# A change to a kernel

A Trainium2 kernel in raw Bass. Each change is traced through the code before it is run; then its result is given, and at the end why.

## The inputs

From the reference program:

~~~python
kernel_name = 'mk_seq_postln_d1_jaxref_r8_e10f01'
~~~

The reference program's inputs, by name, type and shape:

~~~text
L0_attn_x: float32 [8, 512, 128]
L0_attn_Wq: float32 [128, 128]
L0_attn_bq: float32 [128]
L0_attn_Wk: float32 [128, 128]
L0_attn_bk: float32 [128]
L0_attn_Wv: float32 [128, 128]
L0_attn_bv: float32 [128]
L0_attn_Wo: float32 [128, 128]
L0_attn_bo: float32 [128]
L0_attn_phase_modulators: float32 [16, 16]
L0_attn_interference_weights: float32 [16]
L0_ffn_index_b: int32 [256]
L0_ffn_index_t: int32 [256]
L0_ffn_sw1: float32 [64, 128]
L0_ffn_sb1: float32 [64]
L0_ffn_sw2: float32 [64, 128]
L0_ffn_sb2: float32 [64]
L0_ffn_sw3: float32 [128, 64]
L0_ffn_sb3: float32 [128]
L0_ffn_s_ln_g: float32 [64]
L0_ffn_s_ln_b: float32 [64]
L0_ffn_sg_w: float32 [1, 128]
L0_ffn_sg_b: float32 [1]
L0_ffn_eg_w: float32 [8, 128]
L0_ffn_eg_b: float32 [8]
L0_ffn_exp_bias: float32 [8]
L0_ffn_ew1: float32 [8, 64, 128]
L0_ffn_eb1: float32 [8, 64]
L0_ffn_ew2: float32 [8, 64, 128]
L0_ffn_eb2: float32 [8, 64]
L0_ffn_ew3: float32 [8, 128, 64]
L0_ffn_eb3: float32 [8, 128]
L0_ffn_sel_ln_g: float32 [64]
L0_ffn_sel_ln_b: float32 [64]
~~~

## The kernel

This version passes the check below. Parts that the changes do not touch are left out, as marked.

~~~python
from contextlib import ExitStack
import numpy as np
import concourse.bass as bass
from concourse import mybir
ALU = mybir.AluOpType
ACT = mybir.ActivationFunctionType
AX = mybir.AxisListType
F32 = mybir.dt.float32
F32R = mybir.dt.float32r
I32 = mybir.dt.int32
I16 = mybir.dt.int16
BF16 = mybir.dt.bfloat16
P = 128
B, S, E = 8, 512, 128
H, D = 16, 8
W = 16
HID = 64
EXPERTS = 8
M = 256
NB = 4
NG = B // NB
T = S // P
GT = NB * T
NT = B * T
UNITS = NG * H
L = 32
SCALE = float(1.0 / np.sqrt(D))
# ... lines 28 to 32 left out
SLOTS = 3
W_GROUPS = [(0, 3), (3, 3), (6, 3), (9, 3), (12, 3), (15, 1)]
WA = W - 1
X_COLS = NB * S
SHARED_B = 2
ACT_LAST = T * X_COLS - (NB - SHARED_B) * S
PIECES = T + 1
LOG2_E = float(np.log2(np.e))
# ... lines 41 to 55 left out
NWG = len(W_GROUPS)
GROUP_AT = [0, 1, 2, 3, 5, 4]
FIRST_OF = {w0: g for g, (w0, n) in enumerate(W_GROUPS)}
LAST_OF = {w0 + n - 1: g for g, (w0, n) in enumerate(W_GROUPS)}
# ... lines 60 to 67 left out
A = D + 1
VPAD = (SLOTS - 1) * A
LOOP_TILES, LOOP_CHUNKS = 2, GT // 2
# ... lines 71 to 80 left out
FF_EXP_STEP = 19
def postln_kernel(nc, a):
    with ExitStack() as ctx:
# ... lines 84 to 87 left out
        x_group = sb("x_group", [P, NB * S])
        comb = sb("comb", [P, NT, E])
        s_t = sb("s_t", [P, 2, T * NB * S])
        x_rows = s_t[:, 1, 0:NT * E].rearrange("p (j e) -> p j e", e=E)
        probs = sb("probs", [P, 2, T * NB * S])
        weighted = sb("weighted", [P, SLOTS, GT * D])
        summed = sb("summed", [P, SLOTS, GT * D])
        o_sb = sb("o_sb", [P, 2, S])
        q_t = sb("q_t", [P, S])
        k_t = sb("k_t", [P, S])
        v_t = sb("v_t", [P, S])
        m_pad = sb("m_pad", [P, T, P])
        v_pad = sb("v_pad", [P, 2, GT, A + 2 * VPAD])
        r_z = sb("r_z", [P, GT * SLOTS])
        x_y = sb("x_y", [P, X_COLS])
        x_p = sb("x_p", [P, X_COLS])
        x_next = x_p[:]
        x_2k = sb("x_2k", [P, X_COLS], BF16)
        x_n = x_2k[:].bitcast(I16)
        c2_last = sb("c2_last", [P, 2, H])
        ln_one = sb("ln_one", [P, 1])
        ident = sb("ident", [P, P])
        w_qkv = sb("w_qkv", [P, 3, E])
        b_qkv = sb("b_qkv", [P, 3, H])
        w_head = sb("w_head", [P, 2, 3, L])
        b_head = sb("b_head", [P, 2, 3])
        c2 = sb("c2", [P, W, H])
# ... lines 115 to 117 left out
        pm = probs[:, 1, 0:4 * W * H].rearrange("p (k n) -> p k n", k=4)
        w_o = sb("w_o", [P, E])
        sw12 = comb[:, NT - 1, :]
        sw12_t = sb("sw12_t", [P, 2 * HID])
        sw3 = comb[:, NT - 3:NT - 1, :].rearrange("p a (c h) -> p a c h", h=HID)
        sw3_t = sb("sw3_t", [P, 2, P])
# ... lines 124 to 142 left out
        loop_chunk = new_chunk(LOOP_TILES, from_loop_memory)
# ... lines 144 to 176 left out
        order = sb("order", [P, EXPERTS])
# ... lines 178 to 181 left out
        ones = bound[:, 0:P]
        w_sq = bound[:, P:3 * P]
        b_sq = bound[:, 3 * P:5 * P].rearrange("p (i e) -> p i e", i=2)
        by_head = bound[:, 5 * P:5 * P + 2 * H].rearrange("p (i h) -> p i h", i=2)
        w_sums = bound[:, 6 * P:8 * P]
        b_rows = bound[:, 8 * P:11 * P].rearrange("p (i e) -> p i e", i=3)
        b_own = bound[:, 11 * P:14 * P].rearrange("p (i e) -> p i e", i=3)
        row_dim = bound[:, 14 * P:14 * P + D]
        no_dim = bound[:, 15 * P:15 * P + 1]
        x_squares = probs[:, 0, 0:NT * E].rearrange("p (j e) -> p j e", e=E)
        wave = [probs[:, i // 4, (i % 4) * NB * S:(i % 4 + 1) * NB * S].rearrange("p (b k) -> p b k", b=NB) for i in range(8)]
        cos_small = x_y[:, P:P + 3 * NB].rearrange("p (i b) -> p i b", i=3)
        psum = ctx.enter_context(nc.psum_tensor("psum", [P, 8, S], F32))
        prep = psum[:, 0:4, :]
        o_ps = [psum[:, 4, :], psum[:, 5, :]]
        ot_ps = psum[:, 6, :].rearrange("p (j l) -> p j l", l=L)
# ... lines 198 to 206 stand in the diff
                 "qa_ready st_done st_copied exp_done pv_done o_copied ot_done rz_done norm_done sum_done comb_done chain "
                 "ffw_turned ffw_ready xr_loaded xb_ready cs_ready x1_ready x1_stored y2_ready out_stored "
                 "ff_pe1 ff_pe2 ff_pe3 ff_pe4 ff_pe6 ff_pe7 ff_dve1 ff_dve3 ff_dve4 ff_dve5 ff_dve6 ff_exp "
                 "x1b_ready stats_ready rstd_chain rstd_ready ln_ready x1_act tt_act piece_ready piece_used piece_chain u_act y2_act").split()
        s = {n: sem(n) for n in names}
        x_dram = a["L0_attn_x"].rearrange("b (t p) e -> p (b t) e", p=P)
        out_dram = a["out"].rearrange("b (t p) e -> p (b t) e", p=P)
        x1_dram = a["x1"].rearrange("(j p) e -> p j e", p=P)
        def on_all(ap, n):
            return ap.rearrange("(o n) -> o n", o=1).broadcast_to([P, n])
# ... lines 217 to 220 left out
        def one_way(eng):
            eng.wait_ge(s["flag_ready"], 1)
# ... lines 223 to 233 left out
        def cos_pe(pe):
            with pe.Fori(0, UNITS) as u:
                pe.wait_ge(s["c_staged"], u + 1)
                pe.wait_ge(s["c_free"], u + 1)
                pe.wait_ge(s["xg_loaded"], u // H * 16 + 16)
# ... lines 239 to 279 left out
        def cos_dve(dve):
            with dve.Fori(0, UNITS) as u:
# ... lines 282 to 284 left out
                nc.vector.tensor_scalar(k_t[:], prep[:, 1, :], b_head[:, 0, 1:2], None, ALU.add).then_inc(s["c_qkv"], 1)
                dve.wait_ge(s["c_vturned"], u + 1)
                nc.vector.tensor_copy(v_pad[:, 0, :, VPAD:VPAD + A].rearrange("p (b t) e -> p t b e", b=NB),
                                      prep[:, 3, :].rearrange("p (t b l) -> p t b l", t=T, b=NB)[:, :, :, 0:A]).then_inc(s["c_v"], 1)
                for qt in range(T):
# ... lines 290 to 293 left out
                    with dve.Fori(0, W) as w:
# ... lines 295 to 306 left out
                        nc.vector.tensor_scalar(wave[1], wave[1], float(np.pi), None, ALU.min).then_inc(s["c_angle"], 1)
                        dve.wait_ge(s["c_cos"], t1)
                        link(nc.vector.tensor_tensor(wave[2], wave[2], wave[0], ALU.mult))
                        nc.vector.tensor_reduce(cos_small[:, 0, :], wave[2], AX.X, ALU.max, negate=True).then_inc(s["c_max"], 1)
# ... lines 311 to 319 left out
                    nc.vector.tensor_copy(cos_small[:, 2, 0:1], cos_small[:, 1, 0:1]).then_inc(s["c_sum"], 1)
                    dve.wait_ge(s["c_turned"], n1)
                    nc.vector.tensor_copy(wave[5], psum[:, 4:8, :]).then_inc(s["c_copied"], 1)
                    dve.wait_ge(s["c_out"], n1)
                    g, h = u // H, u % H
                    nc.vector.tensor_copy(
                        comb[:, bass.ds(g * GT + qt, NB, T), bass.ds(h * D, D)],
                        prep[:, 0, 0:NB * D].rearrange("p (b d) -> p b d", d=D)).then_inc(s["c_tile"], 1)
                dve.wait_ge(s["c_tile"], u * T + T)
                nc.vector.tensor_copy(cos_small[:, 2, 0:1], cos_small[:, 1, 0:1]).then_inc(s["comb_done"], 1)
                nc.vector.tensor_copy(cos_small[:, 2, 1:2], cos_small[:, 1, 1:2]).then_inc(s["c_free"], 1)
# ... lines 331 to 339 stand in the diff
                    .then_inc(s["i_loaded"], 16)
            sp.wait_ge(s["sw3_zeroed"], 1)
            for dst, name in ((w_o[:], "L0_attn_Wo"), (sw12[0:HID, :], "L0_ffn_sw1"), (sw12[HID:P, :], "L0_ffn_sw2"),
                              (sw3[:, 0, 0, :], "L0_ffn_sw3"), (sw3[:, 1, 1, :], "L0_ffn_sw3")):
                sp.dma_start(dst, a[name]).then_inc(s["ffw_loaded"], 16)
            for i, at, name, n in ((BO, 0, "L0_attn_bo", E), (SB12, 0, "L0_ffn_sb1", HID), (SB12, HID, "L0_ffn_sb2", HID),
                                   (SB3, 0, "L0_ffn_sb3", E), (LN_S, 0, "L0_ffn_s_ln_g", HID), (LN_S, HID, "L0_ffn_s_ln_b", HID),
                                   (LN_X, 0, "L0_ffn_sel_ln_g", HID), (LN_X, HID, "L0_ffn_sel_ln_b", HID)):
                sp.dma_start(rows[:, i, at:at + n], on_all(a[name], n)).then_inc(s["ffw_loaded"], 16)
            sp.wait_ge(s["x_copied"], NT // 4)
            sp.dma_start(a["x_next"], x_next).then_inc(s["xn_stored"], 16)
            sp.wait_ge(s["xn_stored"], 16)
            fast = one_way(sp)
            with sp.If(fast == 1):
                sp.wait_ge(s["proj_done"], H)
                sp.dma_start(x_group[:], a["x_next"]).then_inc(s["xg_loaded"], 16)
            with sp.Else():
                sp.wait_ge(s["c_proj"], H)
                sp.dma_start(x_group[:], a["x_next"]).then_inc(s["xg_loaded"], 16)
            with sp.Fori(0, LOOP_CHUNKS) as k:
                tile = bass.ds(k * LOOP_TILES, LOOP_TILES)
                sp.dma_start(loop_chunk.xr, x_dram[:, tile, :]).then_inc(s["xr_loaded"], 16)
                sp.wait_ge(s["x1_ready"], k + 1)
                sp.dma_start(x1_dram[:, tile, :], loop_chunk.x1).then_inc(s["x1_stored"], 16)
                sp.wait_ge(s["y2_ready"], k + 2)
                sp.dma_start(out_dram[:, tile, :], loop_chunk.y).then_inc(s["out_stored"], 16)
            with sp.If(fast == 1):
                sp.wait_ge(s["proj_done"], UNITS)
                sp.dma_start(x_bo, x_dram[:, GT:NT, :]).then_inc(s["xr_loaded"], 16)
            with sp.Else():
                sp.wait_ge(s["c_proj"], UNITS)
                sp.dma_start(x_bo, x_dram[:, GT:NT, :]).then_inc(s["xr_loaded"], 16)
            sp.wait_ge(s["e_zeroed"], 1)
            for dst, src in ((ew[:, 0, :, :], a["L0_ffn_ew1"].rearrange("(c e) h d -> (e h) c d", c=EC)),
# ... lines 374 to 381 left out
                sp.dma_start(dst, src).then_inc(s["e_loaded"], 16)
            for ready, act_ready, dram, src, stored in (("x1_ready", "x1_act", x1_dram, rest.x1, "x1_stored"),
                                                        ("y2_ready", "y2_act", out_dram, rest.y, "out_stored")):
                n = HALF * TAIL_TILES
                sp.wait_ge(s[ready], LOOP_CHUNKS + HALF + (1 if ready == "y2_ready" else 0))
                sp.dma_start(dram[:, GT:GT + n, :], src[:, 0:n, :]).then_inc(s[stored], 16)
                sp.wait_ge(s[act_ready], TAIL_CHUNKS - HALF)
                sp.dma_start(dram[:, GT + n:NT, :], src[:, n:GT, :]).then_inc(s[stored], 16)
            sp.wait_ge(s["x1_stored"], ALL_STORED)
            sp.wait_ge(s["out_stored"], ALL_STORED)
        @block.gpsimd
        def _(pool):
            nc.gpsimd.memset(ident[:], 0.0).then_inc(s["masks_zeroed"], 1)
            nc.gpsimd.memset(minus_half[:], -0.5)
            nc.gpsimd.memset(quarter[:], 0.25)
            nc.gpsimd.memset(w_head[:], 0.0).then_inc(s["masks_zeroed"], 1)
            pool.wait_ge(s["masks_zeroed"], 2)
            nc.gpsimd.affine_select(out=ident[:], in_=ident[:], compare_op=ALU.not_equal, fill=1.0, base=0,
                                    pattern=[[-1, P]], channel_multiplier=1).then_inc(s["masks_ready"], 1)
            def stage(n, p, done=s["staged"]):
                h = n % H
                nc.gpsimd.tensor_copy(w_head[:, p, :, 0:D], w_qkv[:, :, bass.ds(h * D, D)])
                if done is s["c_staged"]:
                    nc.gpsimd.tensor_copy(c2_head[:, p, :], c2[:, :, bass.ds(h, 1)])
                nc.gpsimd.tensor_copy(b_head[:, p, :], b_qkv[:, :, bass.ds(h, 1)]).then_inc(done, 1)
            def rstd_pool(k, norm):
                ch, n, base = loop_chunk, k * NORMS + norm + 1, (k * NORMS + norm) * 4
                var, y, t = ch.var, ch.rstd, ch.nt
# ... lines 410 to 413 left out
                nc.gpsimd.tensor_tensor(var, sq_e, sq_o, ALU.add).then_inc(s["rstd_chain"], 1)
# ... lines 415 to 417 left out
                nc.gpsimd.tensor_scalar(var, var, 1.0 / (HID if norm == 1 else E), EPS, ALU.mult, ALU.add).then_inc(s["rstd_chain"], 1)
# ... lines 419 to 421 left out
                nc.gpsimd.tensor_tensor(var, var, t, ALU.add).then_inc(s["rstd_chain"], 1)
                pool.wait_ge(s["rstd_chain"], base + 4)
                nc.gpsimd.tensor_tensor(y, var, minus_half[:], ALU.pow).then_inc(s["rstd_ready"], 1)
            def add_rows(ch, k, loaded):
                pool.wait_ge(s["xr_loaded"], loaded)
                nc.gpsimd.tensor_tensor(ch.xb, ch.xr, rows[:, BO:BO + 1, :].broadcast_to([P, ch.k, E]), ALU.add) \
                    .then_inc(s["xb_ready"], 1)
            def add_sb3(ch, k, ready=None):
                pool.wait_ge(*(ready or (s["x1_ready"], k + 1)))
# ... lines 431 to 439 stand in the diff
            fast = one_way(pool)
            with pool.If(fast == 1):
                for g in range(NG):
                    if g == 1:
                        pool.wait_ge(s["ffw_loaded"], 16 * 13)
                    with pool.Fori(g * H // 2, (g + 1) * H // 2) as i:
                        for half in range(2):
                            pool.wait_ge(s["exp_done"], (i * 2 + half) * WA + 1)
                            stage(i * 2 + half + 1, 1 - half)
                            if g == 1 and half == 0:
                                k = i - H // 2
                                pool.wait_ge(s["comb_done"], H)
                                pool.wait_ge(s["y2_ready"], k + 1)
                                nc.gpsimd.tensor_copy(comb_chunk, comb[:, bass.ds(k * LOOP_TILES, LOOP_TILES), :]) \
                                    .then_inc(s["cs_ready"], 1)
                                add_rows(loop_chunk, k, k * 16 + 16)
                                rstd_pool(k, 0)
                                add_sb3(loop_chunk, k)
                            if g == 1 and half == 1:
                                rstd_pool(i - H // 2, 1)
# ... lines 460 to 466 stand in the diff
                pool.wait_ge(s["ffw_loaded"], 16 * 13)
                with pool.Fori(0, LOOP_CHUNKS) as k:
                    pool.wait_ge(s["c_free"], UNITS + 1)
                    pool.wait_ge(s["y2_ready"], k + 1)
                    nc.gpsimd.tensor_copy(comb_chunk, comb[:, bass.ds(k * LOOP_TILES, LOOP_TILES), :]) \
                        .then_inc(s["cs_ready"], 1)
                    add_rows(loop_chunk, k, k * 16 + 16)
# ... lines 474 to 478 left out
            nc.gpsimd.tensor_tensor(x_bo, x_bo, rows[:, BO:BO + 1, :].broadcast_to([P, GT, E]), ALU.add).then_inc(s["xb_ready"], 1)
            pool.wait_ge(s["i_ready"], 1)
            pool.wait_ge(s["x1_stored"], ALL_STORED)
# ... lines 482 to 487 left out
            pool.wait_ge(s["out_stored"], ALL_STORED)
            for j in range(MT):
                pool.indirect_dma_start(a["out"].rearrange("b t e -> (b t) e"), bass.IndirectOffsetOnAxis(index[:, 2, j:j + 1], 0),
                                        moe.y[:, j, :], None).then_inc(s["scattered"], 16)
            pool.wait_ge(s["scattered"], 16 * MT)
        @block.scalar
        def _(act):
            act.dma_start(pm[:, 0, :], on_all(a["L0_attn_phase_modulators"].rearrange("w h -> (w h)"), W * H)) \
                .then_inc(s["pm_loaded"], 16)
# ... lines 497 to 538 stand in the diff
                    exp_of_h(loop_chunk, k)
            def copy_tile(stage, c, done, n=TAIL_TILES):
                ch, k, t0 = chunk_of(c)
                act.wait_ge(s[f"ff_pe{stage}"], k + 1)
                nc.scalar.activation(ch.tt[:, 0:n, :].rearrange("p k e -> p (k e)"), tail_bank(stage, c)[:, 0:n * E], ACT.Copy) \
                    .then_inc(s[done], 1)
            def scale_tiles(src, dst, chunks, done):
                for c in chunks:
                    for j in range(c * TAIL_TILES, (c + 1) * TAIL_TILES):
                        last = nc.scalar.activation(dst[:, j, :], src[:, j, :], ACT.Identity, bias=tail.shift[:, j, :],
                                                    scale=tail.rstd[:, j, :])
# ... lines 550 to 555 left out
            nc.scalar.activation(gate_t, psum[:, 3, 0:G], ACT.Copy).then_inc(s["ew_ready"], 1)
# ... lines 557 to 563 left out
            nc.scalar.activation(gates, gates, ACT.Exp, scale=-1.0).then_inc(s["m_act"], 1)
            act.wait_ge(s["m_dve"], 3)
            nc.scalar.activation(moe.e, moe.h[:, :, 0:HID], ACT.Exp, scale=-1.0).then_inc(s["m_act"], 1)
            act.wait_ge(s["m_dve"], 4)
            nc.scalar.activation(pair, pair, ACT.Exp).then_inc(s["m_act"], 1)
# ... lines 569 to 574 left out
        def piece_dve(dve, n, op, u, p, h):
# ... lines 576 to 578 left out
            scale = c2_last[:, w - (WA - 1), h:h + 1]
            at, y, t = x_n[:, 0:cols], x_y[:, 0:cols], x_p[:, 0:cols]
            if op == 0:
                dve.wait_ge(s["piece_ready"], piece + 1)
                nc.vector.tensor_scalar(at, scores, scale, LOWEST_Y, ALU.mult, ALU.max).then_inc(s["piece_chain"], 1)
# ... lines 584 to 590 left out
            if op == 3:
                dve.wait_ge(s["piece_used"], piece + 1)
# ... lines 593 to 606 left out
        def piece_pe(pe, n, u):
            pe.wait_ge(s["piece_ready"], u * PIECES + (n + 2))
            if n == 0:
                pe.wait_ge(s["o_copied"], max(u * NWG + 1, 2))
            wg, kt = (NWG - 1, n) if n < T else (LAST_OF[WA - 1], T - 1)
            c0 = VPAD if n < T else VPAD - A * SLOT_OF[WA - 1]
            for b in range(NB) if n < T else range(SHARED_B, NB):
                at = b * S if n < T else (b - SHARED_B) * S
                last = nc.tensor.matmul(products_of(u, wg)[L * b:L * b + SLOTS * A, :],
# ... lines 616 to 638 stand in the diff
                for b in range(NB):
                    last = nc.tensor.matmul(banks(qt)[:, b, :], q_t[L * b:L * b + D, qt * P:(qt + 1) * P],
# ... lines 641 to 658 stand in the diff
                    last = nc.tensor.matmul(banks(kt)[:, b, :], k_t[L * b:L * b + R_AUG, kt * P:(kt + 1) * P],
                                            q_t[L * b:L * b + R_AUG, :], start=True, stop=True)
                last.then_inc(s["st_done"], 1)
# ... lines 662 to 668 stand in the diff
                nc.vector.tensor_scalar(k_t[:], prep[:, 1, :], b_head[:, p, 1:2], None, ALU.add).then_inc(s["qkv_ready"], 1)
            if 2 <= step < 2 + T:
                qt = step - 2
                dve.wait_ge(s["scores_done"], n * T + (qt + 1))
                nc.vector.tensor_reduce(m_pad[:, qt, :].rearrange("p (b l) -> p b l", l=L)[:, :, R_M:R_M + 1],
                                        banks(qt), AX.X, ALU.max, negate=True).then_inc(s["max_done"], 1)
            if step == 2 + T:
                dve.wait_ge(s["mrow_done"], n + 1)
                nc.vector.tensor_copy(v_pad[:, p, :, VPAD:VPAD + A].rearrange("p (b t) e -> p t b e", b=NB),
                                      prep[:, 1, :].rearrange("p (t b l) -> p t b l", t=T, b=NB)[:, :, :, 0:A])
                dve.wait_ge(s["qkv_ready"], n + 1)
# ... lines 680 to 690 stand in the diff
            if stage == 1:
                for j in range(ch.k):
                    last = nc.tensor.transpose(tile_of(bank, j), source[:, j, :], ident[:])
                last.then_inc(s["ff_pe1"], 1)
            if stage == 2:
                pe.wait_ge(s["ff_dve1"], k + 1)
                for j in range(ch.k):
                    last = nc.tensor.matmul(tile_of(bank, j), ch.tt[:, j, :], w_o[:], start=True, stop=True)
# ... lines 699 to 729 left out
        def rstd_of(link, ch, n):
            var, y, t = ch.var, ch.rstd, ch.nt
# ... lines 732 to 904 left out
        def tail_dve(dve):
# ... lines 906 to 961 left out
            done = tail.part(0, GT + MT)
            link(tile_stats(done, done.xb))
            rstd_of(link, done, E)
            shifts(done)
            for ch, k in chunks[:HALF]:
                scaled(ch, ch.xb, ch.y).then_inc(s["y2_ready"], 1)
            experts = tail.part(GT, MT)
# ... lines 969 to 998 stand in the diff
                    n1 = v * NWG + (at + 1)
                    pe.wait_ge(s["o_copied"], n1 + 2)
                    pe.wait_ge(s["norm_done"], n1)
                    for qt in range(T):
                        last = nc.tensor.transpose(psum[:, 6, qt * P:(qt + 1) * P],
                                                   o_sb[:, at % 2, qt * P:(qt + 1) * P], ident[:])
                    last.then_inc(s["ot_done"], 1)
                for u in range(UNITS):
                    g, p, k = u // H, u % 2, (u - H) // 2
                    def ff_step(m):
                        if g == 1 and m in FF_STEPS:
# ... lines 1010 to 1012 left out
                            if stage in (1, 6):
                                pe.wait_ge(s["st_copied"], min(u + 1, UNITS - 1) * T + T)
                            ff_pe(pe, stage, loop_chunk, k, ff_bank, comb_chunk)
                    for w in range(WA):
                        for v, n in due(u, w, PRODUCT_STEPS, LAST_PRODUCT_STEPS):
                            piece_pe(pe, n, v)
                        pe.wait_ge(s["exp_done"], u * WA + (w + 1))
                        if w in FIRST_OF:
                            wg = FIRST_OF[w]
                            pe.wait_ge(s["o_copied"], max(u * NWG + (wg + 1 if wg >= 2 else 2 * wg), 2))
# ... lines 1023 to 1031 left out
                        last.then_inc(s["pv_done"], 1)
# ... lines 1033 to 1048 left out
            pe.wait_ge(s["y2_ready"], LOOP_CHUNKS + 1)
# ... lines 1050 to 1059 left out
                    ch, k, t0 = chunk_of(c)
                    ready = {3: (s["x1_act"], c - HALF + 1), 4: (s["tt_act"], c - HALF + 1)}[stage] if stage in (3, 4) and c >= HALF else None
                    ff_pe(pe, stage, ch, k, tail_bank(stage, c), comb[:, t0:t0 + ch.k, :], ready)
            experts_down_pe(pe)
        @block.vector
        def _(dve):
            nc.vector.memset(half_pi[:], float(np.pi / 2))
            nc.vector.memset(ln_one[:], float(np.log(EXP2_ONE))).then_inc(s["piece_ready"], 1)
# ... lines 1068 to 1073 stand in the diff
            dve.wait_ge(s["c2_step"], 1)
            nc.vector.tensor_scalar(pm[:, 1, :], pm[:, 1, :], MAGIC, None, ALU.subtract).then_inc(s["c2_step"], 1)
            dve.wait_ge(s["c2_step"], 2)
            for i, part in enumerate(TWO_PI_PARTS):
                nc.vector.scalar_tensor_tensor(out=pm[:, 0, :], in0=pm[:, 1, :], scalar=-part, in1=pm[:, 0, :],
                                               op0=ALU.mult, op1=ALU.add).then_inc(s["c2_step"], 1)
# ... lines 1080 to 1097 stand in the diff
                                         b_rows.rearrange("p i (h d) -> p i h d", d=D), by_dim, ALU.mult))
# ... lines 1099 to 1110 stand in the diff
                dve.wait_ge(s["r_max"], 1)
                link(nc.vector.scalar_tensor_tensor(out=w_sums, in0=w_sums, scalar=x_sq[:, NT:NT + 1],
                                                    in1=b_sq.rearrange("p i e -> p (i e)"), op0=ALU.mult, op1=ALU.add))
                link(nc.vector.tensor_reduce(by_head, w_sums.rearrange("p (i h d) -> p i h d", i=2, d=D), AX.X, ALU.add))
                link(nc.vector.tensor_tensor(by_head[:, 0, :], by_head[:, 0, :], by_head[:, 1, :], ALU.mult))
                link(nc.vector.tensor_reduce(by_head[:, 1, 0:1], by_head[:, 0, :], AX.X, ALU.max))
# ... lines 1117 to 1154 stand in the diff
                def copy_products(v, at):
                    wg = GROUP_AT[at]
                    if wg == NWG - 1:
                        dve.wait_ge(s["piece_used"], v * PIECES + (T + 1))
                    else:
                        dve.wait_ge(s["pv_done"], v * WA + (sum(W_GROUPS[wg]) + 3))
                        if wg == LAST_OF[WA - 1]:
                            dve.wait_ge(s["piece_used"], v * PIECES + (PIECES + 1))
                    nc.vector.tensor_copy(o_sb[:, at % 2, :], products_of(v, wg)).then_inc(s["o_copied"], 1)
                def weigh(v, at):
# ... lines 1165 to 1169 left out
                    nc.vector.reciprocal(rz, ot[:, :, :, D]).then_inc(s["rz_done"], 1)
                    dve.wait_ge(s["rz_done"], n1 * 2 - 1)
                    nc.vector.tensor_tensor(rz, rz, iw[:, w0:w0 + n].rearrange("p (o r) -> p o r", o=1)
                                            .broadcast_to([P, GT, n]), ALU.mult).then_inc(s["rz_done"], 1)
                    dve.wait_ge(s["rz_done"], n1 * 2)
                    dst = (weighted if at else summed)[:, 0:n, :]
                    dve.wait_ge(s["sum_done"], v * NWG + max(at, 1))
                    nc.vector.tensor_tensor(
                        dst.rearrange("p r (j d) -> p j r d", d=D), ot[:, :, :, 0:D],
                        rz.rearrange("p j (r o) -> p j r o", o=1).broadcast_to([P, GT, n, D]),
                        ALU.mult).then_inc(s["norm_done"], 1)
                    if at:
                        dve.wait_ge(s["norm_done"], n1 + 1)
                        nc.vector.tensor_tensor(summed[:, 0:n, :], summed[:, 0:n, :], dst, ALU.add) \
                            .then_inc(s["sum_done"], 1)
                    if at == NWG - 1:
                        vg, h = v // H, v % H
                        dve.wait_ge(s["sum_done"], v * NWG + NWG)
                        nc.vector.tensor_tensor(weighted[:, 0, :], summed[:, 0, :], summed[:, 1, :], ALU.add) \
                            .then_inc(s["sum_done"], 1)
                        dve.wait_ge(s["sum_done"], v * NWG + (NWG + 1))
# ... lines 1191 to 1231 left out
def kernel(**inputs):
# ... lines 1233 to 1238 left out
    for name in _INS:
        x = _np.ascontiguousarray(inputs[name])
        arrays[f"in_{name}_dram"] = x
        args[name] = nc.dram_tensor(f"in_{name}_dram", x.shape, _mybir.dt.from_np(x.dtype), kind="ExternalInput").ap()
    args["x1"] = nc.dram_tensor("x1_dram", (4096, 128), _mybir.dt.float32, kind="Internal").ap()
    args["x_next"] = nc.dram_tensor("x_next_dram", (128, 2048), _mybir.dt.float32, kind="Internal").ap()
    args["out"] = nc.dram_tensor("out_0_dram", _OUT, _mybir.dt.float32, kind="ExternalOutput").ap()
# ... lines 1246 to 1248 left out
~~~

## The check

Each version is built for the chip and then run in the instruction-level simulator with its race detector on. The run must end, and the outputs must be finite and agree with the reference within bounds. A version can fail by a data race, a semaphore race, a deadlock, NaN or inf, wrong values, a read of memory that it has not written, or a refusal by the build. The simulator fills memory that was never written with NaN and refuses most reads of bytes that still belong to an earlier tile.

## Change 1, to the kernel above

~~~diff
--- before.py
+++ after.py
@@ -198,9 +198,9 @@
         ff_bank = psum[:, 3, :]
         def products_of(v, wg):
             return psum[:, 7, :] if wg == NWG - 1 else o_ps[(v * (NWG - 1) + wg) % 2]
-        names = ("x_loaded x2_loaded sw3_zeroed w_loaded ffw_loaded pm_loaded xg_loaded masks_zeroed b_loaded masks_ready xn_stored "
+        names = ("x_loaded_0 x_loaded_1 x_loaded_2 x_loaded_3 x2_loaded w_staged qk_projected w_summed_copied first_exp sw3_zeroed w_loaded ffw_loaded pm_loaded xg_loaded masks_zeroed b_loaded masks_ready xn_stored "
                  "i_loaded i_ready e_loaded e_zeroed ew_turned ew_ready gathered scattered m_pe m_dve m_act "
-                 "x_squared b_step st_shared  r_ready r_max ones_ready w_summed bound_chain flag_ready "
+                 "x_squared b_step r_ready r_max ones_ready w_summed bound_chain flag_ready "
                  "c_free c_staged c_proj c_qkv c_vturned c_v c_scores c_angle c_cos c_max c_exp c_sum c_turned "
                  "c_copied c_out c_tile c_chain "
                  "c2_step cos_done x_turned x_copied staged proj_done qkv_ready scores_done max_done mrow_done "
@@ -331,9 +331,8 @@
         block = ctx.enter_context(nc.Block())
         @block.sync
         def _(sp):
-            sp.dma_start(x_rows[:, 0:GT, :], x_dram[:, 0:GT, :]).then_inc(s["x_loaded"], 16)
-            for i, name in enumerate(("L0_attn_bq", "L0_attn_bk", "L0_attn_bv")):
-                sp.dma_start(b_rows[:, i, :], on_all(a[name], E)).then_inc(s["b_loaded"], 16)
+            for b in range(NB):
+                sp.dma_start(x_rows[:, b * T:(b + 1) * T, :], x_dram[:, b * T:(b + 1) * T, :]).then_inc(s[f"x_loaded_{b}"], 16)
             sp.dma_start(x_rows[:, GT:NT, :], x_dram[:, GT:NT, :]).then_inc(s["x2_loaded"], 16)
             for i, name in enumerate(("L0_ffn_index_b", "L0_ffn_index_t")):
                 sp.dma_start(index[:, i, :], a[name].rearrange("(j p) -> p j", p=P), allow_slow_non_contiguous=True) \
@@ -431,9 +430,9 @@
                 nc.gpsimd.tensor_tensor(ch.x1b, ch.x1, rows[:, SB3:SB3 + 1, :].broadcast_to([P, ch.k, E]), ALU.add) \
                     .then_inc(s["x1b_ready"], 1)
             pool.wait_ge(s["w_loaded"], 16 * 3)
+            nc.gpsimd.tensor_copy(w_head[:, 0, :, 0:D], w_qkv[:, :, 0:D]).then_inc(s["w_staged"], 1)
             pool.wait_ge(s["b_step"], B_LINKS)
-            pool.wait_ge(s["c2_step"], 7)
-            stage(0, 0)
+            nc.gpsimd.tensor_copy(b_head[:, 0, :], b_qkv[:, :, 0]).then_inc(s["staged"], 1)
             pool.wait_ge(s["r_ready"], 1)
             nc.gpsimd.partition_all_reduce(x_sq[:, NT:NT + 1], x_sq[:, NT:NT + 1], P, bass.bass_isa.ReduceOp.max) \
                 .then_inc(s["r_max"], 1)
@@ -460,7 +459,8 @@
                                 rstd_pool(i - H // 2, 2)
             with pool.Else():
                 pool.wait_ge(s["st_copied"], T)
-                pool.wait_ge(s["st_shared"], T // 2)
+                pool.wait_ge(s["c2_step"], 7)
+                pool.wait_ge(s["exp_done"], 1)
                 with pool.Fori(0, UNITS) as u:
                     pool.wait_ge(s["c_free"], u + 1)
                     stage(u, 0, s["c_staged"])
@@ -497,42 +497,56 @@
             act.dma_start(iw[:], on_all(a["L0_attn_interference_weights"], W)).then_inc(s["pm_loaded"], 16)
             for i, name in enumerate(("L0_attn_Wq", "L0_attn_Wk", "L0_attn_Wv")):
                 act.dma_start(w_qkv[:, i, :], a[name]).then_inc(s["w_loaded"], 16)
+            for i, name in enumerate(("L0_attn_bq", "L0_attn_bk", "L0_attn_bv")):
+                act.dma_start(b_rows[:, i, :], on_all(a[name], E)).then_inc(s["b_loaded"], 16)
             act.wait_ge(s["c2_step"], 6)
             nc.scalar.activation(pm[:, 3, :], pm[:, 2, :], ACT.Sin, bias=half_pi[:, 0:1], scale=-1.0).then_inc(s["cos_done"], 1)
             act.preload_act_table(ACT.Exp)
-            act.wait_ge(s["x_loaded"], 16)
-            act.wait_ge(s["x2_loaded"], 16)
             for j in range(NT):
+                if j < GT and j % T == 0:
+                    act.wait_ge(s[f"x_loaded_{j // T}"], 16)
+                if j == GT:
+                    act.wait_ge(s["x2_loaded"], 16)
                 last = nc.scalar.activation(x_squares[:, j, :], x_rows[:, j, :], ACT.Square, accum_out=x_sq[:, j:j + 1])
             last.then_inc(s["x_squared"], 1)
-            for kt in range(1, T, 2):
+            for b in range(NB):
+                act.wait_ge(s["x_turned"], NB + b + 1)
+                nc.scalar.activation(x_next[:, b * S:(b + 1) * S], psum[:, 2 + b, :], ACT.Copy).then_inc(s["x_copied"], 1)
+            act.wait_ge(s["ffw_turned"], 1)
+            nc.scalar.activation(sw12_t[:], psum[:, 6, 0:P], ACT.Copy)
+            nc.scalar.activation(sw3_t[:].rearrange("p a n -> p (a n)"), psum[:, 6, P:3 * P], ACT.Copy).then_inc(s["ffw_ready"], 1)
+            act.wait_ge(s["c2_step"], 7)
+            scales = [act.alloc_register(f"scale{n}") for n in range(2)]
+            act.reg_load(scales[0], c2[0:1, 0, 0:1].bitcast(I32))
+            for kt in range(T):
                 act.wait_ge(s["st_done"], kt + 1)
-                nc.scalar.activation(s_t[:, 0, kt * NB * S:(kt + 1) * NB * S], psum[:, 4:8, :].rearrange("p b q -> p (b q)"),
-                                     ACT.Copy).then_inc(s["st_shared"], 1)
-            act.wait_ge(s["st_shared"], T // 2)
+                nc.scalar.activation(probs[:, 0, kt * X_COLS:(kt + 1) * X_COLS],
+                                     psum[:, kt % 2 * NB:(kt % 2 + 1) * NB, :].rearrange("p b q -> p (b q)"), ACT.Exp, scale=scales[0]) \
+                    .then_inc(s["exp_done" if kt == T - 1 else "first_exp"], 1)
             def exp_of_h(ch, k):
                 act.wait_ge(s["ff_dve4"], k + 1)
                 nc.scalar.activation(ch.e, ch.h[:, :, 0:HID], ACT.Exp, scale=-1.0).then_inc(s["ff_exp"], 1)
             fast = one_way(act)
-            act.wait_ge(s["c2_step"], 7)
-            scales = [act.alloc_register(f"scale{n}") for n in range(2)]
             with act.If(fast == 1):
+                def exps(u, p, i, g, first=0):
+                    act.wait_ge(s["st_copied"], u * T + T)
+                    for w in range(first, WA):
+                        act.reg_load(scales[(p + w) % 2], c2[0:1, w, bass.ds(u - g * H, 1)].bitcast(I32))
+                        if g == 1 and p * WA + w == FF_EXP_STEP:
+                            exp_of_h(loop_chunk, i - H // 2)
+                        act.wait_ge(s["pv_done"], u * WA + (w + 2))
+                        if w == WA - 1:
+                            nc.scalar.activation(probs[:, (p + w) % 2, 0:ACT_LAST], s_t[:, p, 0:ACT_LAST], ACT.Exp,
+                                                 bias=ln_one[:, 0:1], scale=scales[(p + w) % 2]).then_inc(s["exp_done"], 1)
+                            continue
+                        nc.scalar.activation(probs[:, (p + w) % 2, :], s_t[:, p, :], ACT.Exp,
+                                             scale=scales[(p + w) % 2]).then_inc(s["exp_done"], 1)
+                exps(0, 0, 0, 0, first=1)
+                exps(1, 1, 0, 0)
                 for g in range(NG):
-                    with act.Fori(g * H // 2, (g + 1) * H // 2) as i:
+                    with act.Fori(max(g * H // 2, 1), (g + 1) * H // 2) as i:
                         for p in range(2):
-                            u = i * 2 + p
-                            act.wait_ge(s["st_copied"], u * T + T)
-                            for w in range(WA):
-                                act.reg_load(scales[(p + w) % 2], c2[0:1, w, bass.ds(u - g * H, 1)].bitcast(I32))
-                                if g == 1 and p * WA + w == FF_EXP_STEP:
-                                    exp_of_h(loop_chunk, i - H // 2)
-                                act.wait_ge(s["pv_done"], u * WA + (w + 2))
-                                if w == WA - 1:
-                                    nc.scalar.activation(probs[:, (p + w) % 2, 0:ACT_LAST], s_t[:, p, 0:ACT_LAST], ACT.Exp,
-                                                         bias=ln_one[:, 0:1], scale=scales[(p + w) % 2]).then_inc(s["exp_done"], 1)
-                                    continue
-                                nc.scalar.activation(probs[:, (p + w) % 2, :], s_t[:, p, :], ACT.Exp,
-                                                     scale=scales[(p + w) % 2]).then_inc(s["exp_done"], 1)
+                            exps(i * 2 + p, p, i, g)
             with act.Else():
                 cos_act(act)
                 with act.Fori(0, LOOP_CHUNKS) as k:
@@ -616,23 +630,36 @@
                                         v_pad[:, u % 2, b * T + kt, c0:c0 + SLOTS * A],
                                         x_p[:, at:at + S], start=(n == 0), stop=(n == T - 1 or (n == T and u < UNITS - 1)))
             last.then_inc(s["piece_used"], 1)
+        def turn_x(pe, g, b, bank):
+            for j in range(T):
+                last = nc.tensor.transpose(psum[:, bank, j * P:(j + 1) * P], x_rows[:, g * GT + b * T + j, :], ident[:])
+            last.then_inc(s["x_turned"], 1)
         def prep_pe(pe, step, n, p, group, first=False):
             def banks(j):
                 return psum[:, 4:8, :] if first and j % 2 else prep
             if step == 1:
-                pe.wait_ge(s["staged"], n + 1)
+                pe.wait_ge(*((s["w_staged"], 1) if first else (s["staged"], n + 1)))
                 if not first:
                     pe.wait_ge(s["st_copied"], n * T)
                 if not first:
                     pe.wait_ge(s["xg_loaded"], group * 16 + 16)
                 for i in range(3):
                     for b in range(NB):
+                        if first and i == 0:
+                            pe.wait_ge(s["x_copied"], b + 1)
                         last = nc.tensor.matmul(prep[L * b:L * b + L, i, :], w_head[:, p, i, :],
                                                 x_group[:, b * S:(b + 1) * S], start=True, stop=True)
+                    if first and i == 1:
+                        last.then_inc(s["qk_projected"], 1)
                 last.then_inc(s["proj_done"], 1)
+                if first:
+                    pe.wait_ge(s["ones_ready"], 1)
+                    nc.tensor.matmul(psum[:, 7, 0:2 * E], ones, w_sq, start=True, stop=True).then_inc(s["w_summed"], 1)
             if 2 <= step < 2 + T:
                 qt = step - 2
-                if qt == 0 or (first and qt == 1):
+                if first and qt == 1:
+                    pe.wait_ge(s["w_summed_copied"], 1)
+                elif qt == 0:
                     pe.wait_ge(s["qkv_ready"], n + 1)
                 else:
                     pe.wait_ge(s["max_done"], n * T + (qt - 1 if first else qt))
@@ -641,18 +668,37 @@
                                             k_t[L * b:L * b + D, :], start=True, stop=True)
                 last.then_inc(s["scores_done"], 1)
             if step == 2 + T:
-                pe.wait_ge(s["max_done"], n * T + T)
+                pe.wait_ge(s["max_done"], n * T + T - int(first))
                 for qt in range(T):
                     nc.tensor.transpose(prep[:, 1, qt * P:(qt + 1) * P], v_t[:, qt * P:(qt + 1) * P], ident[:])
+                if first:
+                    pe.wait_ge(s["x2_loaded"], 16)
+                    for b in range(2):
+                        turn_x(pe, 1, b, 2 + b)
+                    pe.wait_ge(s["max_done"], T)
                 for qt in range(T):
                     last = nc.tensor.transpose(prep[:, 0, qt * P:(qt + 1) * P], m_pad[:, qt, :], ident[:])
                 last.then_inc(s["mrow_done"], 1)
+                if first:
+                    for b in range(2, NB):
+                        turn_x(pe, 1, b, 2 + b)
+                    pe.wait_ge(s["ffw_loaded"], 16 * 13)
+                    nc.tensor.transpose(psum[:, 6, 0:P], sw12, ident[:])
+                    nc.tensor.transpose(psum[:, 6, P:2 * P], sw3[:, 0, :, :].rearrange("p a h -> p (a h)"), ident[:])
+                    nc.tensor.transpose(psum[:, 6, 2 * P:3 * P], sw3[:, 1, :, :].rearrange("p a h -> p (a h)"), ident[:]) \
+                        .then_inc(s["ffw_turned"], 1)
             if 4 + T <= step < 4 + 2 * T:
                 kt = step - 4 - T
-                if kt == 0 or (first and kt == 1):
+                if kt == 0:
                     pe.wait_ge(s["qa_ready"], n + 1)
+                    if first:
+                        pe.wait_ge(s["x_copied"], NB + 2)
+                elif first and kt == 1:
+                    pe.wait_ge(s["x_copied"], 2 * NB)
+                    pe.wait_ge(s["ffw_ready"], 1)
                 elif first:
-                    pe.wait_ge(s["st_shared" if kt % 2 else "st_copied"], kt // 2)
+                    pe.wait_ge(s["st_copied"], kt - 1)
+                    pe.wait_ge(s["first_exp"], kt - 1)
                 else:
                     pe.wait_ge(s["st_copied"], n * T + kt)
                 for b in range(NB):
@@ -662,7 +708,16 @@
         def prep_dve(dve, step, n, p, first=False):
             def banks(j):
                 return psum[:, 4:8, :] if first and j % 2 else prep
-            if step == 1:
+            if step == 1 and first:
+                dve.wait_ge(s["staged"], 1)
+                dve.wait_ge(s["qk_projected"], 1)
+                nc.vector.tensor_scalar(q_t[:], prep[:, 0, :], b_head[:, p, 0:1], SCALE, ALU.add, ALU.mult)
+                nc.vector.tensor_scalar(k_t[:], prep[:, 1, :], b_head[:, p, 1:2], None, ALU.add).then_inc(s["qkv_ready"], 1)
+                dve.wait_ge(s["proj_done"], 1)
+                nc.vector.tensor_scalar(v_t[:], prep[:, 2, :], b_head[:, p, 2:3], None, ALU.add)
+                dve.wait_ge(s["w_summed"], 1)
+                nc.vector.tensor_copy(w_sums, psum[:, 7, 0:2 * E]).then_inc(s["w_summed_copied"], 1)
+            elif step == 1:
                 dve.wait_ge(s["proj_done"], n + 1)
                 nc.vector.tensor_scalar(v_t[:], prep[:, 2, :], b_head[:, p, 2:3], None, ALU.add)
                 nc.vector.tensor_scalar(q_t[:], prep[:, 0, :], b_head[:, p, 0:1], SCALE, ALU.add, ALU.mult)
@@ -680,11 +735,9 @@
                 nc.vector.tensor_tensor(q_t[:], prep[:, 0, :], q_t[:], ALU.add).then_inc(s["qa_ready"], 1)
             if 4 + T <= step < 4 + 2 * T:
                 kt = step - 4 - T
-                if not (first and kt % 2):
-                    dve.wait_ge(s["st_done"], n * T + (kt + 1))
-                    nc.vector.tensor_copy(s_t[:, p, kt * NB * S:(kt + 1) * NB * S],
-                                          banks(kt).rearrange("p b q -> p (b q)")) \
-                        .then_inc(s["st_copied"], 1 + T // 2 if first and kt == T - 2 else 1)
+                dve.wait_ge(s["st_done"], n * T + (kt + 1))
+                nc.vector.tensor_copy(s_t[:, p, kt * NB * S:(kt + 1) * NB * S],
+                                      banks(kt).rearrange("p b q -> p (b q)")).then_inc(s["st_copied"], 1)
         def tile_of(bank, j, n=E):
             return bank[:, j * E:j * E + n]
         def ff_pe(pe, stage, ch, k, bank, source=None, ready=None):
@@ -969,30 +1022,12 @@
             scaled(experts, experts.xb, experts.y).then_inc(s["m_dve"], 1)
         @block.tensor
         def _(pe):
-            def turn_x(g):
-                pe.wait_ge(s["x_loaded" if g == 0 else "x2_loaded"], 16)
-                for q in range(4):
-                    n = g * 4 + q
-                    if q >= 2:
-                        pe.wait_ge(s["x_copied"], n - 1)
-                    for j in range(4):
-                        last = nc.tensor.transpose(psum[:, 4 + q % 2, j * P:(j + 1) * P], x_rows[:, n * 4 + j, :], ident[:])
-                    last.then_inc(s["x_turned"], 1)
             pe.wait_ge(s["masks_ready"], 1)
-            turn_x(0)
-            pe.wait_ge(s["ones_ready"], 1)
-            nc.tensor.matmul(psum[:, 7, 0:2 * E], ones, w_sq, start=True, stop=True).then_inc(s["w_summed"], 1)
-            pe.wait_ge(s["x_copied"], 4)
+            for b in range(NB):
+                pe.wait_ge(s[f"x_loaded_{b}"], 16)
+                turn_x(pe, 0, b, NB + b)
             for step in range(W):
                 prep_pe(pe, step, 0, 0, 0, first=True)
-            pe.wait_ge(s["st_shared"], T // 2)
-            turn_x(1)
-            pe.wait_ge(s["ffw_loaded"], 16 * 13)
-            pe.wait_ge(s["x_copied"], 8)
-            nc.tensor.transpose(psum[:, 7, 0:P], sw12, ident[:])
-            nc.tensor.transpose(psum[:, 7, P:2 * P], sw3[:, 0, :, :].rearrange("p a h -> p (a h)"), ident[:])
-            nc.tensor.transpose(psum[:, 7, 2 * P:3 * P], sw3[:, 1, :, :].rearrange("p a h -> p (a h)"), ident[:]) \
-                .then_inc(s["ffw_turned"], 1)
             fast = one_way(pe)
             with pe.If(fast == 1):
                 def turn_products(v, at):
@@ -1068,6 +1103,16 @@
             nc.vector.memset(comb[:, NT - 3:NT - 1, :], 0.0).then_inc(s["sw3_zeroed"], 1)
             nc.vector.memset(m_pad[:], 0.0).then_inc(s["xg_loaded"], 16)
             nc.vector.memset(ones, 1.0)
+            for e in range(EXPERTS):
+                nc.vector.memset(order[:, e:e + 1], float(EXPERTS - e))
+            nc.vector.memset(v_pad[:], 0.0)
+            nc.vector.memset(r_z[:], 0.0).then_inc(s["pv_done"], 3)
+            nc.vector.memset(loop_chunk.var, 0.0).then_inc(s["norm_done"], 1)
+            nc.vector.memset(summed[:], 0.0).then_inc(s["sum_done"], 1)
+            nc.vector.memset(loop_chunk.nt, 0.0).then_inc(s["y2_ready"], 1)
+            nc.vector.memset(cos_small[:], 0.0).then_inc(s["c_free"], 1)
+            nc.vector.memset(loop_chunk.rstd, 0.0).then_inc(s["x1_stored"], 16)
+            nc.vector.memset(loop_chunk.mean, 0.0).then_inc(s["out_stored"], 16)
             dve.wait_ge(s["pm_loaded"], 32)
             nc.vector.tensor_scalar(iw[:], iw[:], 1.0 / W, None, ALU.mult)
             nc.vector.tensor_scalar(pm[:, 1, :], pm[:, 0, :], float(1 / (2 * np.pi)), MAGIC, ALU.mult, ALU.add).then_inc(s["c2_step"], 1)
@@ -1080,18 +1125,15 @@
                 dve.wait_ge(s["c2_step"], 3 + i)
             nc.vector.scalar_tensor_tensor(out=pm[:, 2, :], in0=pm[:, 0, :], scalar=-1.0, in1=pm[:, 0, :],
                                            op0=ALU.mult, op1=ALU.max).then_inc(s["c2_step"], 1)
-            dve.wait_ge(s["cos_done"], 1)
-            nc.vector.tensor_tensor(c2[:].rearrange("p w h -> p (w h)"), pm[:, 3, :], pm[:, 3, :], ALU.mult).then_inc(s["c2_step"], 1)
-            def copy_x(g):
-                for q in range(4):
-                    dve.wait_ge(s["x_turned"], g * 4 + q + 1)
-                    nc.vector.tensor_copy((x_group[:], x_next)[g][:, q * S:(q + 1) * S], psum[:, 4 + q % 2, :]).then_inc(s["x_copied"], 1)
             by_batch = ident[:].rearrange("p (b l) -> p b l", l=L)
             dve.wait_ge(s["masks_ready"], 1)
             link = Linked(dve, s["b_step"], 0)
             link(nc.vector.tensor_reduce(row_dim, by_batch[:, :, 0:D].rearrange("p b d -> p d b"), AX.X, ALU.add))
             link(nc.vector.tensor_reduce(no_dim, row_dim, AX.X, ALU.add))
             nc.vector.tensor_scalar(no_dim, no_dim, -1.0, 1.0, ALU.mult, ALU.add)
+            for b in range(NB):
+                dve.wait_ge(s["x_turned"], b + 1)
+                nc.vector.tensor_copy(x_group[:, b * S:(b + 1) * S], psum[:, NB + b, :]).then_inc(s["x_copied"], 1)
             dve.wait_ge(s["b_loaded"], 16 * 3)
             by_dim = row_dim.rearrange("p (i o d) -> p i o d", i=1, o=1).broadcast_to([P, 3, H, D])
             link(nc.vector.tensor_tensor(b_own.rearrange("p i (h d) -> p i h d", d=D),
@@ -1099,12 +1141,11 @@
             link(nc.vector.tensor_reduce(b_qkv[:], b_own.rearrange("p i (h d) -> p i h d", d=D), AX.X, ALU.add))
             link(nc.vector.tensor_scalar(b_qkv[:, 1:3, :], b_qkv[:, 1:3, :], no_dim, None, ALU.add))
             assert link.n == B_LINKS, link.n
-            copy_x(0)
             dve.wait_ge(s["w_loaded"], 16 * 3)
             w_qk = w_qkv[:, 0:2, :].rearrange("p i e -> p (i e)")
             nc.vector.tensor_tensor(w_sq, w_qk, w_qk, ALU.mult).then_inc(s["ones_ready"], 1)
-            dve.wait_ge(s["w_summed"], 1)
-            nc.vector.tensor_copy(w_sums, psum[:, 7, 0:2 * E])
+            dve.wait_ge(s["cos_done"], 1)
+            nc.vector.tensor_tensor(c2[:].rearrange("p w h -> p (w h)"), pm[:, 3, :], pm[:, 3, :], ALU.mult).then_inc(s["c2_step"], 1)
             def bound_of_scores():
                 link = Linked(dve, s["bound_chain"], 0)
                 link(nc.vector.tensor_tensor(b_sq, b_rows[:, 0:2, :], b_rows[:, 0:2, :], ALU.mult))
@@ -1117,38 +1158,20 @@
                 nc.vector.tensor_scalar(flag[:], by_head[:, 1, 0:1], COS_ONE / (4 * SCALE * SCALE), None, ALU.is_le) \
                     .then_inc(s["flag_ready"], 1)
             for step in range(W):
+                if step == 2 + T:
+                    bound_of_scores()
+                    dve.wait_ge(s["c2_step"], 7)
+                    nc.vector.tensor_scalar(c2_last[:], c2[:, WA - 1:W, :], LOG2_E, None, ALU.mult).then_inc(s["piece_used"], 1)
                 prep_dve(dve, step, 0, 0, first=True)
                 if step == 3:
                     dve.wait_ge(s["x_squared"], 1)
                     nc.vector.tensor_reduce(x_sq[:, NT:NT + 1], x_sq[:, 0:NT], AX.X, ALU.max).then_inc(s["r_ready"], 1)
-                if step == 1:
-                    nc.vector.memset(v_pad[:], 0.0)
-                    nc.vector.memset(r_z[:], 0.0).then_inc(s["pv_done"], 3)
-                    nc.vector.memset(loop_chunk.var, 0.0).then_inc(s["norm_done"], 1)
-                    nc.vector.memset(summed[:], 0.0).then_inc(s["sum_done"], 1)
-                    nc.vector.memset(loop_chunk.nt, 0.0).then_inc(s["y2_ready"], 1)
-                    nc.vector.memset(cos_small[:], 0.0).then_inc(s["c_free"], 1)
-                    nc.vector.memset(loop_chunk.rstd, 0.0).then_inc(s["x1_stored"], 16)
-                    nc.vector.memset(loop_chunk.mean, 0.0).then_inc(s["out_stored"], 16)
-                if step == 8:
-                    bound_of_scores()
-            for e in range(EXPERTS):
-                nc.vector.memset(order[:, e:e + 1], float(EXPERTS - e))
             dve.wait_ge(s["i_loaded"], 32)
             nc.vector.scalar_tensor_tensor(out=index[:, 2, :], in0=index[:, 0, :], scalar=float(S), in1=index[:, 1, :],
                                            op0=ALU.mult, op1=ALU.add).then_inc(s["i_ready"], 1)
-            copy_x(1)
-            dve.wait_ge(s["x_copied"], 8)
-            nc.vector.memset(psum[:, 4:6, :], 0.0)
+            dve.wait_ge(s["st_copied"], T)
+            nc.vector.memset(r_z[:], 0.0).then_inc(s["o_copied"], 2)
             dve.wait_ge(s["xn_stored"], 16)
-            dve.wait_ge(s["ffw_turned"], 1)
-            nc.vector.tensor_copy(sw12_t[:], psum[:, 7, 0:P])
-            nc.vector.tensor_copy(sw3_t[:].rearrange("p a n -> p (a n)"), psum[:, 7, P:3 * P]).then_inc(s["ffw_ready"], 1)
-            dve.wait_ge(s["ffw_ready"], 1)
-            nc.vector.memset(psum[:, 7, :], 0.0).then_inc(s["o_copied"], 2)
-            dve.wait_ge(s["c2_step"], 7)
-            nc.vector.tensor_scalar(c2_last[:], c2[:, WA - 1:W, :], LOG2_E, None, ALU.mult).then_inc(s["piece_used"], 1)
-            dve.wait_ge(s["st_shared"], T // 2)
             dve.wait_ge(s["piece_used"], 1)
             fast = one_way(dve)
             with dve.If(fast == 1):
~~~

### Trace

1. Hunks in diff order.
 - Names: `x_loaded` splits into `x_loaded_0..3`; `w_staged`, `qk_projected`, `w_summed_copied`, `first_exp` appear; `st_shared` goes.
 - SP: x group 0 in four DMAs; the bias loads move to the ACT queue.
 - Pool: `stage(0, 0)` becomes two copies, `w_staged` then `staged`; the slow branch gains waits on `c2_step` 7 and `exp_done` 1.
 - ACT: squares wait per batch; ACT copies `x_next` from banks 2..5 and the FFN weights from bank 6; the first exp of unit 0 is read from PSUM; `exps` starts at `first=1`.
 - PE: `turn_x` takes a bank; first-unit projection, scores, transposes and st waits change; `w_sq` matmul moves after the projections.
 - DVE: the first unit's step 1 becomes q, k (inc), then v, then `w_sums`; st copies now take every kt; memsets move up; the memsets of banks 4, 5, 7 go; `bound_of_scores` and `c2_last` move to step 6.

2. Loads. `x_loaded_b` gets one 16 each and is waited at 16, by PE in `turn_x` and by ACT at j = 0, 4, 8, 12. One DMA per semaphore, so the full 16 means landed, as the Trainium skill's DMA page says. `b_loaded` still totals 48. These close.

3. Group 0 turning. PE writes banks 4..7 with `x_turned` 1..4; DVE copies `psum[:, NB + b, :]` after `b + 1` and increments `x_copied` 1..4. PE's i = 0 projection waits `x_copied` b + 1, so after b = 3 all four banks are drained. The bank 7 write of `w_sq` comes later on PE, behind that wait. Closed. The matmul needs `w_head`: `w_staged` is incremented by the Pool copy, which follows the `masks_ready` affine work; the `w_head` memset was covered by `masks_zeroed` 2. Closed.

4. First-unit step 1, banks. The projections write prep banks i = 0, 1, 2 in partitions L*b. `qk_projected` rises on i = 1, b = 3; `proj_done` on i = 2, b = 3. The skill's TensorE page says matmuls complete in program order, so each increment covers the banks before it. DVE waits `staged` 1 and `qk_projected` 1, then reads bank 0 into `q_t` and bank 1 into `k_t` while PE may write bank 2. Different banks, so no conflict.

5. Then the DVE order is: `nc.vector.tensor_scalar(k_t[:], prep[:, 1, :], ...).then_inc(s["qkv_ready"], 1)`, then `dve.wait_ge(s["proj_done"], 1)`, then `nc.vector.tensor_scalar(v_t[:], prep[:, 2, :], ...)` with no increment, then `w_sums` with `w_summed_copied`. The version before read `v_t` first, so its `qkv_ready`, on the last of the three, followed the read of bank 2. Now `qkv_ready` = 1 holds before the bank 2 read begins.

6. Question: which wait keeps PE from overwriting bank 2 during that read? After `proj_done`, PE waits `ones_ready` 1 and writes bank 7 (`w_sq`). At step 2, qt = 0, `banks(0)` is `prep` because `j % 2` is 0. The condition `first and qt == 1` is false, so the branch `elif qt == 0` waits only `qkv_ready` 1. The matmuls then write `banks(qt)[:, b, :]` for b = 0..3, full 512 columns, all 128 partitions: at b = 2 that is `psum[:, 2, :]`, the bank `v_t` is read from.

7. Could another wait order it? `ones_ready` comes from `w_sq`, which DVE issues before step 1, so it says nothing of `v_t`. `w_summed_copied`, issued after `v_t`, is waited only at qt = 1, after the qt = 0 matmuls are issued. `max_done` is used from qt = 2. No PE wait before qt = 0 is met by an increment at or after the `v_t` instruction. A time estimate (two fp32 matmuls of 512 columns before b = 2 start when `k_t` completes, against a 512-element PSUM read) may leave the data intact on one schedule, but it is no order. The write of bank 2 and the read of bank 2 are unordered: a write-after-read race, and a PE write with a DVE read in one bank besides.

8. Later scores. qt = 1 goes to banks 4..7 after `w_summed_copied`, so bank 7 is drained and `v_t` done. qt = 2 waits `max_done` 1, qt = 3 waits 2. At step 6 PE waits `max_done` 3 and transposes `v_t` into bank 1, x of group 1 into banks 2 and 3; qt = 2 had prep and its max is the third. Then `max_done` 4 precedes the m_pad transposes and banks 4, 5, 6. These close.

9. `x_next`: ACT waits `x_turned` 5..8 and reads banks 2..5; `x_copied` runs 5..8. The SP wait `NT // 4` = 8 matches, B = 8 with T = 4 giving NT = 32. PE's kt = 0 st matmuls wait `x_copied` 6 (banks 2, 3 drained); kt = 1 waits 8 and `ffw_ready`, bank 6 drained. Closed.

10. st tiles, kt = 0..3. DVE waits `st_done` kt + 1 and copies `banks(kt)`; ACT waits the same count and runs Exp on `psum[:, kt % 2 * NB:...]`, the same four banks. PE reuses the banks at kt = 2 and 3 after `st_copied` and `first_exp` kt - 1, so writes are ordered. The two readers are not ordered with each other. The skill's PSUM page counts ScalarE-read with VectorE-read on one bank × quadrant as a collision. Whether the race detector reports read against read is not shown; on the chip it would matter. This is a second exposure.

11. Exp output and scale. `reg_load` of c2[0,0,0] follows `c2_step` 7. `probs[:, 0]` also holds `x_squares`, written earlier on ACT itself, and `pm` lies in slot 1. `exp_done` rises once, at kt = 3, matching PE's wait of 1 for w = 0; then `exps(0, ..., first=1)` waits `pv_done` w + 2 against the seed of 3. Counts agree.

12. Removed memsets of banks 4, 5, 7. `copy_products` reads all 128 partitions while products fill 27 rows of 32. The banks were written over all partitions by kt = 1 and 3, so the remainder is finite. PE's products follow `exp_done` 1 and `o_copied` 2 after `st_copied` 4. Closed.

13. Weighing. Step 7 stands on every schedule as a missing order and is met in the first unit, before the step 10 overlap; no deadlock was found on the way. The forecast is a data race on PSUM bank 2 between the `v_t` read and the first scores.

Verdict before the run: it fails with a data race (chance of passing: 8 in 100).

### Result

The version failed with a data race.

~~~text
PsumBankConflict: PSUM bank conflict (core 0): PE WRITE(psum) and the earlier DVE READ(psum) both use PSUM bank 2, partitions 0-31, and nothing orders them: the earlier instruction is DVE instruction #43 and engine PE is only synchronized with DVE instructions through #42.
Prior Instruction I-14497 : DVE TensorScalarPtr wait:S[proj_done]>=1 out=[dt.float32@v_t_set:[[512, 128], [1, 512]]] in=[dt.float32@psum_set+1024:[[4096, 128], [1, 512]], dt.float32@b_head_set+2:[[6, 128], [1, 1]]] op0=AluOpType.add reverse0=False op1=AluOpType.bypass reverse1=False apply_transpose=False is_tensor_scalar_addr=False is_scalar_tensor_tensor=False is_tensor_tensor_scan=False negate_second_output=False 
Current Instruction I-1641 :  PE Matmult out=[dt.float32@psum_set+1024:[[4096, 128], [1, 512]]] in=[dt.float32@k_t_set+32768:[[512, 8], [1, 512]], dt.float32@q_t_set+32768:[[512, 8], [1, 128]]] start_tensor_calc=True stop_tensor_calc=True tile_size=(32, 128) tile_position=(64, 0) 
~~~

## Trying a fix

Steps 5 to 7: DVE #43 is the `v_t` read, #42 the `k_t` instruction with `qkv_ready`; I-1641, at `tile_position=(64, 0)`, is qt = 0, b = 2. That matmul needs `w_summed_copied`, keeping b = 0, 1 early. Step 10's unordered readers need ordering too.

~~~diff
--- before.py
+++ after.py
@@ -521,4 +521,5 @@
             for kt in range(T):
                 act.wait_ge(s["st_done"], kt + 1)
+                act.wait_ge(s["st_copied"], kt + 1)
                 nc.scalar.activation(probs[:, 0, kt * X_COLS:(kt + 1) * X_COLS],
                                      psum[:, kt % 2 * NB:(kt % 2 + 1) * NB, :].rearrange("p b q -> p (b q)"), ACT.Exp, scale=scales[0]) \
@@ -665,4 +666,6 @@
                     pe.wait_ge(s["max_done"], n * T + (qt - 1 if first else qt))
                 for b in range(NB):
+                    if first and qt == 0 and b == 2:
+                        pe.wait_ge(s["w_summed_copied"], 1)
                     last = nc.tensor.matmul(banks(qt)[:, b, :], q_t[L * b:L * b + D, qt * P:(qt + 1) * P],
                                             k_t[L * b:L * b + D, :], start=True, stop=True)
~~~

`w_summed_copied` rises after the `v_t` read on DVE, and its own input, `w_summed`, is issued by PE before the scores, so the new wait can be met. ACT now reads each st tile after DVE's copy; PE reuses banks only after both, and `st_copied` rises without ACT's Exps for the first two tiles, so no cycle forms. The remaining risk is a hidden conflict in left-out lines, such as an alias of `bound`. Chance of passing: 77 in 100.

The patched version passed the check.

The run confirms that the bank 2 write is now ordered behind the `v_t` read; the patched version was not run on a chip. The patch cures the fault. The wait also covers the `w_sums` copy and holds b = 3 behind b = 2, so it gives up the overlap of those scores with the tail of step 1. The `st_copied` wait gives up the overlap of DVE's copy with ACT's Exp on each of the four tiles; no run tested it alone.

## Why change 1 failed

A wait for a count that a compute instruction raises covers its engine's compute work through that instruction, not a later read. With `v_t` first, the shared increment on `k_t` protected all three banks. The message shows the missing order, and the Trainium skill's PSUM page makes a TensorE write against a VectorE read of one bank × quadrant a collision. Nothing in the failing version keeps a chip from that overlap; whether the timing meets it there is not run.

The trace in hindsight. The forecast of the trace was right. Steps 6 and 7 decided it, and the message confirms both. Step 2 misplaces PE's `x_loaded_b` wait, which stands in the loop that calls `turn_x`.

Step 10's second exposure, DVE's copy and ACT's Exp reading the same banks after the same `st_done` count, is gone from the patched version, where ACT also waits for `st_copied`. No run shows whether the checker objects to two reads; the skill page counts that pair as a collision on the chip.

The failing run stopped too early to test steps 8 to 12; the passing run accepts the lines of theirs that it keeps and reaches, and which branch of `fast` it took is not shown. Step 12 rests partly on product lines left out.

To carry over. When instructions that share one semaphore increment are reordered, check which of them the increment now follows, and for each buffer or PSUM bank that is used after it, which wait stands before the next conflicting access.
